# Rebalancing layer-2 products from the vector engine to GpSimd, with a four-deep product ring, a reordered step schedule, a split hidden-state load, and pooling scratch folded into h2

A Trainium2 kernel in raw Bass, reviewed for correctness before it was run.

## The reference

~~~python
import numpy as np
import jax
import jax.numpy as jnp
def _softmax(x, axis=-1):
    return jax.nn.softmax(x, axis=axis)
def _gelu(x):
    return jax.nn.gelu(x, approximate=True)
def _silu(x):
    return jax.nn.silu(x)
def _sigmoid(x):
    return jax.nn.sigmoid(x)
def _layernorm(x, axis=-1, eps=1e-05):
    m = jnp.mean(x, axis=axis, keepdims=True)
    v = jnp.var(x, axis=axis, keepdims=True)
    return (x - m) / jnp.sqrt(v + eps)
def _scatter_add(tgt, idx, src, axis=0):
    return tgt.at[idx].add(src)
def _segment_sum(src, seg, n):
    return jax.ops.segment_sum(src, seg, n)
kernel_name = 'mk_rec_standalone_d1_rec_r8_d2d4fa'
def setup_inputs(seed: int=0):
    np.random.seed(seed)
    _w = jnp.asarray
    def _rec_inputs():
        import jax
        import jax.numpy as jnp
        _rk = jax.random.key(seed)
        r_x = -0.000292821 + 1.00034 * jax.random.normal(jax.random.fold_in(_rk, 1), (512, 64, 64), jnp.float32)
        return r_x
    r_x = _rec_inputs()
    def _L0_rec_setup():
        import jax, jax.numpy as jnp
        import numpy as np
        B, F, D = (1024, 64, 64)
        key = jax.random.key(seed)
        ks = jax.random.split(key, 7)
        return {'x': jax.random.normal(ks[0], (B, F, D), dtype=jnp.float32), 'W1': jax.random.normal(ks[1], (F, F * F), dtype=jnp.float32) * 0.02, 'b1': jax.random.normal(ks[2], (F,), dtype=jnp.float32) * 0.02, 'W2': jax.random.normal(ks[3], (F, F * F), dtype=jnp.float32) * 0.02, 'b2': jax.random.normal(ks[4], (F,), dtype=jnp.float32) * 0.02, 'Wfc': jax.random.normal(ks[5], (1, 2 * F), dtype=jnp.float32) * 0.02, 'bfc': jax.random.normal(ks[6], (1,), dtype=jnp.float32) * 0.02}
    _L0_rec_all = _L0_rec_setup()
    _L0_rec_in = {k: v for k, v in _L0_rec_all.items() if k in ('W1', 'b1', 'W2', 'b2', 'Wfc', 'bfc')}
    del _L0_rec_all
    return {'r_x': r_x, 'L0_rec_W1': _L0_rec_in['W1'], 'L0_rec_b1': _L0_rec_in['b1'], 'L0_rec_W2': _L0_rec_in['W2'], 'L0_rec_b2': _L0_rec_in['b2'], 'L0_rec_Wfc': _L0_rec_in['Wfc'], 'L0_rec_bfc': _L0_rec_in['bfc']}
def reference(r_x, L0_rec_W1, L0_rec_b1, L0_rec_W2, L0_rec_b2, L0_rec_Wfc, L0_rec_bfc):
    import jax
    import jax.numpy as jnp
    def _L0_rec_ref(x, W1, b1, W2, b2, Wfc, bfc):
        import jax, jax.numpy as jnp
        import numpy as np
        B, F, D = (1024, 64, 64)
        b_, f0, d = x.shape
        x0 = x[:, :, None, :]
        h = x
        xs = []
        for W, b in ((W1, b1), (W2, b2)):
            z = (x0 * h[:, None, :, :]).reshape(b_, f0 * f0, d)
            h = jax.nn.relu(jnp.einsum('oc,bcd->bod', W, z) + b[None, :, None])
            xs.append(h)
        pooled = jnp.sum(jnp.concatenate(xs, axis=1), axis=2)
        return pooled @ Wfc.T + bfc
    y = _L0_rec_ref(r_x, L0_rec_W1, L0_rec_b1, L0_rec_W2, L0_rec_b2, L0_rec_Wfc, L0_rec_bfc)
    return y
_drawn_inputs = setup_inputs
def setup_inputs(seed=0):
    import zlib
    import numpy as np
    out = dict(_drawn_inputs(seed))
    spreads = {}
    factors = {'L0_rec_b2': 4.598}
    for name, (base, spread) in spreads.items():
        noise = np.random.default_rng([zlib.crc32(name.encode()), seed]).standard_normal(out[name].shape)
        drawn = base * np.exp(spread * noise) if base else spread * noise
        out[name] = jnp.asarray(drawn.astype(out[name].dtype))
    for name, factor in factors.items():
        out[name] = (out[name] * factor).astype(out[name].dtype)
    return out
~~~

## The kernel before

This version passed the check below.

~~~python
from contextlib import ExitStack
import numpy as np
import concourse.bass as bass
from concourse import mybir
ALU = mybir.AluOpType
ACT = mybir.ActivationFunctionType
F32 = mybir.dt.float32
P = 128
FEAT = 64
EMB = 64
BATCH = 512
TILE_B = 8
T = TILE_B * EMB
HALVES = 2
PAIRS = BATCH // (TILE_B * HALVES)
BLK = 4
NBLK = FEAT // BLK
MATCH = NBLK - 1
MAIN = MATCH * (NBLK // 2 - 1)
SPARE = MATCH * (NBLK // 2)
NSPARE = P - SPARE
SLOTS = 2 * BLK
DIAG = FEAT + FEAT // 2
C1 = BLK * BLK
C2 = SLOTS * BLK
KS = NBLK // 2 - 1
ORDER = [MATCH] + 2 * list(range(MATCH))
ORDER = ORDER[:1 + MATCH + 2 * KS]
XROWS = len(ORDER) * BLK
HROWS = (1 + MATCH + KS) * BLK
DVE_B = 3
V_RING = 3
G_RING = 2
DMA = 16
def partition_features():
    feats = np.zeros((P, SLOTS), np.int64)
    hblk = np.zeros(P, np.int64)
    four = np.arange(BLK)
    for n in range(MATCH):
        for k in range(1, KS + 1):
            p = n * KS + k - 1
            feats[p] = np.concatenate([(n + 2 * k) % MATCH * BLK + four, n * BLK + four])
            hblk[p] = (n + k) % MATCH
        feats[MAIN + n] = np.concatenate([MATCH * BLK + four, n * BLK + four])
        hblk[MAIN + n] = n
    for s in range(NSPARE):
        one, two = ORDER[s] * BLK, ORDER[s + NSPARE] * BLK
        feats[SPARE + s] = [one, one + 1, two, two + 1, one + 2, one + 3, two + 2, two + 3]
        hblk[SPARE + s] = MATCH
    return feats, hblk
def feature_order():
    return np.array([ORDER[r // BLK] * BLK + r % BLK for r in range(FEAT)])
def build(nc, x, w1, w1t, w2, bias, wfc, bfc, out):
    with ExitStack() as ctx:
        def sb(name, shape):
            return ctx.enter_context(nc.sbuf_tensor(name, shape, F32))
        def sem(name):
            return ctx.enter_context(nc.semaphore(name))
        xs = sb("xs", [P, 2, HALVES, SLOTS, T])
        hrep = sb("hrep", [P, HALVES, BLK, T])
        diag0 = sb("diag0", [DIAG, HALVES, T])
        diag1 = sb("diag1", [DIAG, HALVES, T])
        zv = sb("zv", [P, V_RING, HALVES, BLK, T])
        zg = sb("zg", [P, G_RING, HALVES, BLK, T])
        zd = sb("zd", [DIAG, HALVES, T])
        w1s = sb("w1s", [P, C1 + 1, FEAT])
        w2s = sb("w2s", [P, C2, FEAT])
        bias_s = sb("bias_s", [P, 2])
        wfc_s = sb("wfc_s", [P, 2, HALVES])
        bfc_s = sb("bfc_s", [HALVES, 1])
        h1 = sb("h1", [P, T])
        h2 = sb("h2", [P, T])
        unread = sb("unread", [P, 2, T])
        pooled = sb("pooled", [P, 2, PAIRS, TILE_B])
        out_s = sb("out_s", [HALVES, PAIRS * TILE_B])
        w1t_s = zg[:, 0, 0].rearrange("p b t -> p (b t)")[:, 0:(C1 + 1) * FEAT].rearrange(
            "p (c o) -> p c o", o=FEAT)
        operand = [[ctx.enter_context(nc.psum_tensor(f"operand{b}{h}", [P, T], F32))
                    for h in range(HALVES)] for b in range(DVE_B)]
        acc1 = ctx.enter_context(nc.psum_tensor("acc1", [P, T], F32))
        acc2 = ctx.enter_context(nc.psum_tensor("acc2", [P, T], F32))
        h_dram = nc.dram_tensor("h_scratch", [2, HALVES * HROWS, T], F32, kind="Internal").ap()
        weights_loaded = sem("weights_loaded")
        w1_loaded = sem("w1_loaded")
        w1_summed = sem("w1_summed")
        xa_loaded = [sem(f"xa_loaded{i}") for i in range(2)]
        xb_loaded = [sem(f"xb_loaded{i}") for i in range(2)]
        diag_loaded = sem("diag_loaded")
        operand_ready = sem("operand_ready")
        zv_ready = sem("zv_ready")
        zg_ready = sem("zg_ready")
        zd_ready = sem("zd_ready")
        zv_used = sem("zv_used")
        zg_used = sem("zg_used")
        zd_used = sem("zd_used")
        h1_ready = sem("h1_ready")
        h2_ready = sem("h2_ready")
        h1_pooled = sem("h1_pooled")
        h2_pooled = sem("h2_pooled")
        h1_stored = sem("h1_stored")
        h_loaded = [sem(f"h_loaded{h}") for h in range(HALVES)]
        final_ready = sem("final_ready")
        out_ready = sem("out_ready")
        out_stored = sem("out_stored")
        X_DMAS, DIAG_DMAS, STORE_DMAS, H_DMAS, W_DMAS = 5, 4, 4, 3, 4
        def v_units(phase, b):
            return phase * DVE_B + (b + 1)
        def halves(phase, b, h):
            return phase * (DVE_B * HALVES) + (b * HALVES + h + 1)
        def steps(eng, step):
            step(0, 0, 1)
            with eng.Fori(0, PAIRS // 2 - 2) as j:
                step(j * 2 + 1, 1, j + 2)
                step(j * 2 + 2, 0, j + 2)
            for s in range(PAIRS - 3, PAIRS):
                step(s, s % 2, (s + 1) // 2 + 1)
        def g_unit(s, n, parity):
            n -= 1 if is_last(s) else 0
            return s * 3 + n, (parity + n) % G_RING
        def is_last(s):
            return isinstance(s, int) and s == PAIRS - 1
        def last_phase(s):
            return s * 3 + (2 if is_last(s) else 3)
        block = ctx.enter_context(nc.Block())
        @block.sync
        def _(sp):
            def rows(tensor, index, row, dims, run=BLK):
                whole = tensor[index]
                return bass.AP(tensor=whole.tensor, offset=whole.offset + row * T,
                               ap=[[step * T, n] for step, n in dims] + [[1, run * T]])
            def load_x(g, parity, part):
                loaded = (xa_loaded, xb_loaded)[part][parity]
                dst = xs[:, parity, :, part * BLK:(part + 1) * BLK, :]
                k_step = 2 * BLK if part == 0 else 0
                for h in range(HALVES):
                    sp.dma_start(dst[0:MAIN, h].rearrange("p a t -> p (a t)"),
                                 rows(x, g, h * XROWS + BLK + k_step,
                                      [[BLK, MATCH], [k_step, KS]])).then_inc(loaded, DMA)
                    two = BLK // 2
                    sp.dma_start(dst[SPARE:P, h].rearrange("p (v f) t -> p v (f t)", v=2),
                                 rows(x, g, h * XROWS + part * two,
                                      [[BLK, NSPARE], [NSPARE * BLK, 2]], two)
                                 ).then_inc(loaded, DMA)
                row, step = (0, 0) if part == 0 else (BLK, BLK)
                sp.dma_start(dst[MAIN:SPARE].rearrange("p h a t -> p h (a t)"),
                             rows(x, g, row, [[step, MATCH], [XROWS, HALVES]])
                             ).then_inc(loaded, DMA)
            def load_diag(g):
                xg = x[g]
                for dst, odd in ((diag0, 0), (diag1, 1)):
                    sp.dma_start(dst[0:FEAT], xg[:, 0:FEAT, :].rearrange("h r t -> r h t")
                                 ).then_inc(diag_loaded, DMA)
                    sp.dma_start(dst[FEAT:DIAG], xg[:, odd:FEAT:2, :].rearrange("h r t -> r h t")
                                 ).then_inc(diag_loaded, DMA)
            def spread_h1(g, parity):
                sp.wait_ge(h1_ready, g + 1)
                for h in range(HALVES):
                    sp.dma_start(h_dram[parity, h * HROWS:h * HROWS + FEAT, :], h1[h * FEAT:(h + 1) * FEAT, :]
                                 ).then_inc(h1_stored, DMA)
                    sp.dma_start(h_dram[parity, h * HROWS + FEAT:(h + 1) * HROWS, :],
                                 h1[h * FEAT + BLK:h * FEAT + BLK + KS * BLK, :]
                                 ).then_inc(h1_stored, DMA)
            def load_h(g, parity, stored):
                sp.wait_ge(h1_stored, stored)
                dst = hrep[:, :, :, :].rearrange("p h b t -> p h (b t)")
                for h in range(HALVES):
                    for lo, hi, row, dims in ((0, MAIN, 2 * BLK, [[BLK, MATCH], [BLK, KS]]),
                                              (MAIN, SPARE, BLK, [[BLK, MATCH]]),
                                              (SPARE, P, 0, [[0, NSPARE]])):
                        sp.dma_start(dst[lo:hi, h], rows(h_dram, parity, h * HROWS + row, dims)
                                     ).then_inc(h_loaded[h], DMA)
            sp.dma_start(w1s[:, :, :], w1).then_inc(w1_loaded, DMA)
            sp.dma_start(w1t_s, w1t).then_inc(w1_loaded, DMA)
            load_diag(0)
            load_x(0, 0, 1)
            load_x(0, 0, 0)
            sp.dma_start(w2s[:, :, :], w2).then_inc(weights_loaded, DMA)
            sp.dma_start(bias_s[:, :], bias).then_inc(weights_loaded, DMA)
            sp.dma_start(wfc_s[:, :, :], wfc).then_inc(weights_loaded, DMA)
            sp.dma_start(bfc_s[:, :], bfc).then_inc(weights_loaded, DMA)
            load_x(1, 1, 1)
            load_x(1, 1, 0)
            sp.wait_ge(zd_ready, 1)
            load_diag(1)
            spread_h1(0, 0)
            load_h(0, 0, STORE_DMAS * DMA)
            def value(v):
                if not isinstance(v, int):
                    sp.compute_val(v)
                return v
            def step(s, parity, nth):
                if is_last(s):
                    return
                phase_done = value(halves(s * 3 + 1, DVE_B - 1, 1))
                g_low_done = value(s * 6 + 6)
                phases_done = value(halves(s * 3 + 3, DVE_B - 1, 1))
                g_phases_done = value(s * 6 + 8)
                stored = value((s + 2) * (STORE_DMAS * DMA))
                more = not (isinstance(s, int) and s + 2 >= PAIRS)
                if more:
                    sp.wait_ge(zd_ready, s + 2)
                    load_diag(s + 2)
                    sp.wait_ge(zv_ready, phase_done)
                    sp.wait_ge(zg_ready, g_low_done)
                    load_x(s + 2, parity, 0)
                spread_h1(s + 1, 1 - parity)
                sp.wait_ge(operand_ready, phases_done)
                sp.wait_ge(zg_ready, g_phases_done)
                load_h(s + 1, 1 - parity, stored)
                if more:
                    sp.wait_ge(zv_ready, phases_done)
                    load_x(s + 2, parity, 1)
            steps(sp, step)
            sp.wait_ge(out_ready, 1)
            sp.dma_start(out, out_s[:, :].rearrange("h (g b) -> h g b", b=TILE_B)
                         ).then_inc(out_stored, DMA)
            sp.wait_ge(out_stored, DMA)
        @block.scalar
        def _(act):
            def fill(phase, source, h_loads=None):
                for b in range(DVE_B):
                    for h in range(HALVES):
                        if b == 0 and h_loads is not None:
                            act.wait_ge(h_loaded[h], h_loads)
                        if not (isinstance(phase, int) and phase == 0):
                            act.wait_ge(zv_ready, halves(phase - 1, b, h))
                        act.copy(operand[b][h][:, :], source(b, h)).then_inc(operand_ready, 1)
            def relu(layer, source, dest):
                return act.activation(dest[:, :], source[:, :], ACT.Relu,
                                      bias=bias_s[:, layer:layer + 1])
            def pool_rows(layer, g, h, done):
                if not (isinstance(g, int) and g == 0):
                    act.wait_ge(done, g)
                for b in range(TILE_B):
                    cols = slice(b * EMB, (b + 1) * EMB)
                    last = act.activation(unread[:, layer, cols], h[:, cols], ACT.Copy,
                                          accum_out=pooled[:, layer, g, b:b + 1])
                last.then_inc(done, 1)
            def layer1_end(g, phase):
                act.wait_ge(zv_used, v_units(phase, DVE_B - 1))
                if not (isinstance(g, int) and g == 0):
                    act.wait_ge(h1_stored, g * (STORE_DMAS * DMA))
                relu(0, acc1, h1).then_inc(h1_ready, 1)
                act.wait_ge(h1_ready, g + 1)
                pool_rows(0, g, h1, h1_pooled)
            def layer2_end(phase):
                act.wait_ge(zv_used, v_units(phase, DVE_B - 1))
                relu(1, acc2, h2).then_inc(h2_ready, 1)
            def layer2_pool(g):
                act.wait_ge(h2_ready, g + 1)
                pool_rows(1, g, h2, h2_pooled)
            act.wait_ge(xb_loaded[0], X_DMAS * DMA)
            fill(0, lambda b, h: xs[:, 0, h, BLK + b, :])
            act.wait_ge(weights_loaded, W_DMAS * DMA)
            layer1_end(0, 0)
            def step(s, parity, nth):
                fill(s * 3 + 1, lambda b, h: hrep[:, h, b, :], (s + 1) * (H_DMAS * DMA))
                first = isinstance(s, int) and s == 0
                if not first:
                    layer2_end(s * 3)
                if not is_last(s):
                    act.wait_ge(xb_loaded[1 - parity], nth * (X_DMAS * DMA))
                    fill(s * 3 + 2, lambda b, h: xs[:, 1 - parity, h, BLK + b, :])
                if not first:
                    layer2_pool(s - 1)
                fill(last_phase(s), lambda b, h: hrep[:, h, b, :])
                if not is_last(s):
                    layer1_end(s + 1, s * 3 + 2)
            steps(act, step)
            layer2_end(last_phase(PAIRS - 1))
            layer2_pool(PAIRS - 1)
            act.wait_ge(final_ready, 1)
            act.activation(out_s[:, :], acc1[0:HALVES, 0:PAIRS * TILE_B], ACT.Identity,
                           bias=bfc_s[:, :]).then_inc(out_ready, 1)
        @block.vector
        def _(dve):
            def products(phase, parity, part):
                for b in range(DVE_B):
                    if not (isinstance(phase, int) and phase == 0):
                        dve.wait_ge(zv_used, v_units(phase - 1, b))
                    for h in range(HALVES):
                        dve.wait_ge(operand_ready, halves(phase, b, h))
                        dve.tensor_tensor(
                            zv[:, b, h, :, :], xs[:, parity, h, part * BLK:(part + 1) * BLK, :],
                            operand[b][h][:, :].unsqueeze(1).broadcast_to((P, BLK, T)),
                            ALU.mult).then_inc(zv_ready, 1)
            dve.wait_ge(w1_loaded, 2 * DMA)
            dve.tensor_tensor(w1s[:, :, :], w1s[:, :, :], w1t_s, ALU.add).then_inc(w1_summed, 1)
            dve.wait_ge(xa_loaded[0], X_DMAS * DMA)
            products(0, 0, 0)
            def step(s, parity, nth):
                products(s * 3 + 1, parity, 0)
                if not is_last(s):
                    dve.wait_ge(xa_loaded[1 - parity], nth * (X_DMAS * DMA))
                    products(s * 3 + 2, 1 - parity, 0)
                products(last_phase(s), parity, 1)
            steps(dve, step)
        @block.gpsimd
        def _(pool):
            def products(number, buffer, parity, part, value):
                if not (isinstance(number, int) and number < G_RING):
                    pool.wait_ge(zg_used, number - (G_RING - 1))
                for h in range(HALVES):
                    pool.tensor_tensor(
                        zg[:, buffer, h, :, :], xs[:, parity, h, part * BLK:(part + 1) * BLK, :],
                        value(h).unsqueeze(1).broadcast_to((P, BLK, T)), ALU.mult
                    ).then_inc(zg_ready, 1)
            def diagonal(g):
                pool.wait_ge(diag_loaded, (g + 1) * (DIAG_DMAS * DMA))
                if not (isinstance(g, int) and g == 0):
                    pool.wait_ge(zd_used, g)
                pool.tensor_tensor(zd[:, :, :], diag0[:, :, :], diag1[:, :, :], ALU.mult
                                   ).then_inc(zd_ready, 1)
            pool.wait_ge(xa_loaded[0], X_DMAS * DMA)
            pool.wait_ge(xb_loaded[0], X_DMAS * DMA)
            diagonal(0)
            pool.wait_ge(w1_summed, 1)
            products(0, 0, 0, 0, lambda h: xs[:, 0, h, SLOTS - 1, :])
            diagonal(1)
            def step(s, parity, nth):
                if not is_last(s):
                    pool.wait_ge(xa_loaded[1 - parity], nth * (X_DMAS * DMA))
                    pool.wait_ge(xb_loaded[1 - parity], nth * (X_DMAS * DMA))
                    products(*g_unit(s, 1, parity), 1 - parity, 0,
                             lambda h: xs[:, 1 - parity, h, SLOTS - 1, :])
                for h in range(HALVES):
                    pool.wait_ge(h_loaded[h], (s + 1) * (H_DMAS * DMA))
                for part in range(2):
                    products(*g_unit(s, 2 + part, parity), parity, part,
                             lambda h: hrep[:, h, BLK - 1, :])
                if not (isinstance(s, int) and s + 2 >= PAIRS):
                    diagonal(s + 2)
            steps(pool, step)
        @block.tensor
        def _(pe):
            def chunk(acc, weights, z, first, last):
                rows = z(0).shape[0]
                for h in range(HALVES):
                    mm = pe.matmul(acc[h * FEAT:(h + 1) * FEAT, :], weights[0:rows], z(h),
                                   start=first, stop=last)
                return mm
            def unit(acc, weights, z, first, last):
                for a in range(BLK):
                    mm = chunk(acc, weights[:, a], lambda h: z[:, h, a, :],
                               first and a == 0, last and a == BLK - 1)
                return mm
            def from_vector(phase, b, acc, weights, first=False, last=False):
                pe.wait_ge(zv_ready, halves(phase, b, 1))
                unit(acc, weights[:, b * BLK:(b + 1) * BLK], zv[:, b], first, last
                     ).then_inc(zv_used, 1)
            def from_gpsimd(number, buffer, acc, weights):
                pe.wait_ge(zg_ready, number * HALVES + HALVES)
                unit(acc, weights[:, (BLK - 1) * BLK:BLK * BLK], zg[:, buffer], False, False
                     ).then_inc(zg_used, 1)
            def layer1(phase, number, buffer):
                from_vector(phase, 0, acc1, w1s)
                from_vector(phase, 1, acc1, w1s)
                from_gpsimd(number, buffer, acc1, w1s)
                from_vector(phase, 2, acc1, w1s, last=True)
            def diagonal(g):
                pe.wait_ge(zd_ready, g + 1)
                if not (isinstance(g, int) and g == 0):
                    pe.wait_ge(h1_ready, g)
                chunk(acc1, w1s[0:DIAG, C1], lambda h: zd[:, h, :], True, False
                      ).then_inc(zd_used, 1)
            pe.wait_ge(w1_summed, 1)
            diagonal(0)
            layer1(0, 0, 0)
            pe.wait_ge(weights_loaded, W_DMAS * DMA)
            def step(s, parity, nth):
                if not is_last(s):
                    diagonal(s + 1)
                if not (isinstance(s, int) and s == 0):
                    pe.wait_ge(h2_ready, s)
                low, high = w2s[:, 0:C1], w2s[:, C1:C2]
                for b in range(DVE_B):
                    from_vector(s * 3 + 1, b, acc2, low, first=b == 0)
                if not is_last(s):
                    layer1(s * 3 + 2, *g_unit(s, 1, parity))
                from_vector(last_phase(s), 0, acc2, high)
                from_gpsimd(*g_unit(s, 2, parity), acc2, low)
                from_vector(last_phase(s), 1, acc2, high)
                from_gpsimd(*g_unit(s, 3, parity), acc2, high)
                from_vector(last_phase(s), 2, acc2, high, last=True)
            steps(pe, step)
            pe.wait_ge(h1_pooled, PAIRS)
            pe.wait_ge(h2_pooled, PAIRS)
            for layer in range(2):
                mm = pe.matmul(acc1[0:HALVES, 0:PAIRS * TILE_B], wfc_s[:, layer, :],
                               pooled[:, layer, :, :].rearrange("p g b -> p (g b)"),
                               start=(layer == 0), stop=(layer == 1))
            mm.then_inc(final_ready, 1)
def lay_out(r_x, W1, b1, W2, b2, Wfc, bfc):
    feats, hblk = partition_features()
    order = feature_order()
    tiles = r_x.reshape(PAIRS, HALVES, TILE_B, FEAT, EMB).transpose(0, 1, 3, 2, 4)
    tiles = tiles.reshape(PAIRS, HALVES, NBLK, BLK, T)
    x = tiles[:, :, ORDER].reshape(PAIRS, HALVES, XROWS, T)
    W1 = W1.reshape(FEAT, FEAT, FEAT)[order]
    W2 = W2.reshape(FEAT, FEAT, FEAT)[order]
    w1 = np.zeros((P, C1 + 1, FEAT), W1.dtype)
    w1t = np.zeros_like(w1)
    for b in range(BLK):
        for a in range(BLK):
            i, j = feats[:, a], feats[:, BLK + b]
            use = (np.arange(P) < SPARE) | (i // BLK == j // BLK)
            c = b * BLK + a
            w1[use, c] = W1[:, i, j].T[use]
            w1t[use, c] = W1[:, j, i].T[use]
    i = np.concatenate([order, order[0::2]])
    j = np.concatenate([order, order[1::2]])
    w1[:DIAG, C1] = W1[:, i, j].T
    w1t[FEAT:DIAG, C1] = W1[:, j, i].T[FEAT:]
    w2 = np.zeros((P, C2, FEAT), W2.dtype)
    for s in range(SLOTS):
        for b in range(BLK):
            c = (s // BLK) * C1 + b * BLK + s % BLK
            w2[:, c] = W2[:, feats[:, s], hblk * BLK + b].T
    bias = np.tile(np.stack([b1[order], b2[order]], axis=1), (HALVES, 1))
    wfc = np.zeros((P, 2, HALVES), Wfc.dtype)
    for h in range(HALVES):
        wfc[h * FEAT:(h + 1) * FEAT, :, h] = Wfc[0].reshape(2, FEAT)[:, order].T
    return {"x": x, "w1": w1, "w1t": w1t, "w2": w2, "bias": bias, "wfc": wfc,
            "bfc": np.tile(bfc.reshape(1, 1), (HALVES, 1))}
def kernel(r_x, L0_rec_W1, L0_rec_b1, L0_rec_W2, L0_rec_b2, L0_rec_Wfc, L0_rec_bfc):
    import concourse.bacc as bacc
    from concourse.bass_utils import run_bass_kernel_spmd
    given = (r_x, L0_rec_W1, L0_rec_b1, L0_rec_W2, L0_rec_b2, L0_rec_Wfc, L0_rec_bfc)
    arrays = {n: np.ascontiguousarray(a) for n, a in lay_out(*map(np.asarray, given)).items()}
    nc = bacc.Bacc("TRN2", target_bir_lowering=False, num_devices=1)
    args = [nc.dram_tensor(n, a.shape, F32, kind="ExternalInput").ap() for n, a in arrays.items()]
    out = nc.dram_tensor("out", (BATCH, 1), F32, kind="ExternalOutput").ap()
    build(nc, *args, out.rearrange("(g h b) o -> h g (b o)", h=HALVES, b=TILE_B))
    result = run_bass_kernel_spmd(nc, [arrays], core_ids=[0])
    return result.results[0]["out"]
~~~

## The change

The change moves one of the vector engine's nine products per step to GpSimd, leaving eight for the vector engine and four for GpSimd. The `zv` ring grows to four buffers so the vector engine can run further ahead of the matmuls. To make room, the `unread` scratch is dropped and the pooling copies write into `h2`. The hidden-state replica is loaded in two parts (values 0–2, then value 3), so its next load can start before GpSimd finishes with the last value, and step 0 runs its layer-1 work first.

~~~diff
--- before.py
+++ after.py
@@ -27,11 +27,12 @@
 ORDER = [MATCH] + 2 * list(range(MATCH))
 ORDER = ORDER[:1 + MATCH + 2 * KS]
 XROWS = len(ORDER) * BLK
 HROWS = (1 + MATCH + KS) * BLK
-DVE_B = 3
-V_RING = 3
+OPERANDS = 3
+V_RING = 4
 G_RING = 2
+V_STEP, G_STEP = 8, 4
 DMA = 16
 def partition_features():
     feats = np.zeros((P, SLOTS), np.int64)
     hblk = np.zeros(P, np.int64)
@@ -69,15 +70,14 @@
         wfc_s = sb("wfc_s", [P, 2, HALVES])
         bfc_s = sb("bfc_s", [HALVES, 1])
         h1 = sb("h1", [P, T])
         h2 = sb("h2", [P, T])
-        unread = sb("unread", [P, 2, T])
         pooled = sb("pooled", [P, 2, PAIRS, TILE_B])
         out_s = sb("out_s", [HALVES, PAIRS * TILE_B])
         w1t_s = zg[:, 0, 0].rearrange("p b t -> p (b t)")[:, 0:(C1 + 1) * FEAT].rearrange(
             "p (c o) -> p c o", o=FEAT)
         operand = [[ctx.enter_context(nc.psum_tensor(f"operand{b}{h}", [P, T], F32))
-                    for h in range(HALVES)] for b in range(DVE_B)]
+                    for h in range(HALVES)] for b in range(OPERANDS)]
         acc1 = ctx.enter_context(nc.psum_tensor("acc1", [P, T], F32))
         acc2 = ctx.enter_context(nc.psum_tensor("acc2", [P, T], F32))
         h_dram = nc.dram_tensor("h_scratch", [2, HALVES * HROWS, T], F32, kind="Internal").ap()
         weights_loaded = sem("weights_loaded")
@@ -98,30 +98,55 @@
         h1_pooled = sem("h1_pooled")
         h2_pooled = sem("h2_pooled")
         h1_stored = sem("h1_stored")
         h_loaded = [sem(f"h_loaded{h}") for h in range(HALVES)]
+        h3_loaded = sem("h3_loaded")
         final_ready = sem("final_ready")
         out_ready = sem("out_ready")
         out_stored = sem("out_stored")
         X_DMAS, DIAG_DMAS, STORE_DMAS, H_DMAS, W_DMAS = 5, 4, 4, 3, 4
-        def v_units(phase, b):
-            return phase * DVE_B + (b + 1)
-        def halves(phase, b, h):
-            return phase * (DVE_B * HALVES) + (b * HALVES + h + 1)
+        H3_DMAS = 4
+        LOW, ONE, HIGH = "low", "one", "high"
+        V_VALUES = {LOW: 2, ONE: 3, HIGH: 3}
+        def is_last(s):
+            return isinstance(s, int) and s == PAIRS - 1
+        def order(s):
+            if isinstance(s, int) and s <= 0:
+                return (ONE,) if s < 0 else (ONE, LOW, HIGH)
+            return (LOW, HIGH) if is_last(s) else (LOW, ONE, HIGH)
+        def in_step(s, kind, b):
+            before = order(s)[:order(s).index(kind)]
+            return sum(V_VALUES[k] for k in before) + b
+        def v_unit(s, kind, b):
+            if isinstance(s, int) and s < 0:
+                return b
+            return s * V_STEP + (V_VALUES[ONE] + in_step(s, kind, b))
+        def v_buffer(s, kind, b):
+            assert V_STEP % V_RING == 0 and G_STEP % G_RING == 0
+            if isinstance(s, int) and s < 0:
+                return b
+            return (V_VALUES[ONE] + in_step(s, kind, b)) % V_RING
+        def v_before(s, kind, b):
+            for k in reversed(order(s)[:order(s).index(kind)]):
+                if b < V_VALUES[k]:
+                    return v_unit(s, k, b)
+            if isinstance(s, int) and s <= 0:
+                return None if s < 0 else v_unit(-1, ONE, b)
+            return v_unit(s - 1, HIGH, b)
+        def g_unit(s, n):
+            if isinstance(s, int) and s < 0:
+                return 0, 0
+            n += 0 if is_last(s) else 1
+            return s * G_STEP + n, n % G_RING
+        def made(unit, h=HALVES - 1):
+            return unit * HALVES + (h + 1)
         def steps(eng, step):
             step(0, 0, 1)
             with eng.Fori(0, PAIRS // 2 - 2) as j:
                 step(j * 2 + 1, 1, j + 2)
                 step(j * 2 + 2, 0, j + 2)
             for s in range(PAIRS - 3, PAIRS):
                 step(s, s % 2, (s + 1) // 2 + 1)
-        def g_unit(s, n, parity):
-            n -= 1 if is_last(s) else 0
-            return s * 3 + n, (parity + n) % G_RING
-        def is_last(s):
-            return isinstance(s, int) and s == PAIRS - 1
-        def last_phase(s):
-            return s * 3 + (2 if is_last(s) else 3)
         block = ctx.enter_context(nc.Block())
         @block.sync
         def _(sp):
             def rows(tensor, index, row, dims, run=BLK):
@@ -159,17 +184,29 @@
                                  ).then_inc(h1_stored, DMA)
                     sp.dma_start(h_dram[parity, h * HROWS + FEAT:(h + 1) * HROWS, :],
                                  h1[h * FEAT + BLK:h * FEAT + BLK + KS * BLK, :]
                                  ).then_inc(h1_stored, DMA)
-            def load_h(g, parity, stored):
-                sp.wait_ge(h1_stored, stored)
-                dst = hrep[:, :, :, :].rearrange("p h b t -> p h (b t)")
+            def load_h(parity):
+                first = BLK - 1
                 for h in range(HALVES):
                     for lo, hi, row, dims in ((0, MAIN, 2 * BLK, [[BLK, MATCH], [BLK, KS]]),
                                               (MAIN, SPARE, BLK, [[BLK, MATCH]]),
                                               (SPARE, P, 0, [[0, NSPARE]])):
-                        sp.dma_start(dst[lo:hi, h], rows(h_dram, parity, h * HROWS + row, dims)
+                        sp.dma_start(hrep[lo:hi, h, 0:first, :].rearrange("p b t -> p (b t)"),
+                                     rows(h_dram, parity, h * HROWS + row, dims, first)
                                      ).then_inc(h_loaded[h], DMA)
+            def load_h3(parity):
+                b = BLK - 1
+                for h in range(HALVES):
+                    sp.dma_start(hrep[0:MAIN, h, b, :],
+                                 rows(h_dram, parity, h * HROWS + 2 * BLK + b,
+                                      [[BLK, MATCH], [BLK, KS]], 1)).then_inc(h3_loaded, DMA)
+                sp.dma_start(hrep[MAIN:SPARE, :, b, :],
+                             rows(h_dram, parity, BLK + b, [[BLK, MATCH], [HROWS, HALVES]], 1)
+                             ).then_inc(h3_loaded, DMA)
+                sp.dma_start(hrep[SPARE:P, :, b, :],
+                             rows(h_dram, parity, b, [[0, NSPARE], [HROWS, HALVES]], 1)
+                             ).then_inc(h3_loaded, DMA)
             sp.dma_start(w1s[:, :, :], w1).then_inc(w1_loaded, DMA)
             sp.dma_start(w1t_s, w1t).then_inc(w1_loaded, DMA)
             load_diag(0)
             load_x(0, 0, 1)
@@ -182,119 +219,133 @@
             load_x(1, 1, 0)
             sp.wait_ge(zd_ready, 1)
             load_diag(1)
             spread_h1(0, 0)
-            load_h(0, 0, STORE_DMAS * DMA)
+            sp.wait_ge(h1_stored, STORE_DMAS * DMA)
+            load_h(0)
+            load_h3(0)
             def value(v):
                 if not isinstance(v, int):
                     sp.compute_val(v)
                 return v
             def step(s, parity, nth):
                 if is_last(s):
                     return
-                phase_done = value(halves(s * 3 + 1, DVE_B - 1, 1))
-                g_low_done = value(s * 6 + 6)
-                phases_done = value(halves(s * 3 + 3, DVE_B - 1, 1))
-                g_phases_done = value(s * 6 + 8)
+                more = not (isinstance(s, int) and s + 2 >= PAIRS)
+                v_low_made = value(made(v_unit(s, LOW, 1)))
+                v_high_filled = value(made(v_unit(s, HIGH, 2)))
+                g_low2_made, g_low3_made, g_high_made = (
+                    value(made(g_unit(s, n)[0])) for n in (1, 2, 3))
                 stored = value((s + 2) * (STORE_DMAS * DMA))
-                more = not (isinstance(s, int) and s + 2 >= PAIRS)
                 if more:
                     sp.wait_ge(zd_ready, s + 2)
                     load_diag(s + 2)
-                    sp.wait_ge(zv_ready, phase_done)
-                    sp.wait_ge(zg_ready, g_low_done)
+                spread_h1(s + 1, 1 - parity)
+                sp.wait_ge(h1_stored, stored)
+                sp.wait_ge(operand_ready, v_high_filled)
+                sp.wait_ge(zg_ready, g_low2_made)
+                load_h(1 - parity)
+                if more:
+                    sp.wait_ge(zv_ready, v_low_made)
+                    sp.wait_ge(zg_ready, g_low3_made)
                     load_x(s + 2, parity, 0)
-                spread_h1(s + 1, 1 - parity)
-                sp.wait_ge(operand_ready, phases_done)
-                sp.wait_ge(zg_ready, g_phases_done)
-                load_h(s + 1, 1 - parity, stored)
+                sp.wait_ge(zg_ready, g_high_made)
+                load_h3(1 - parity)
                 if more:
-                    sp.wait_ge(zv_ready, phases_done)
+                    sp.wait_ge(zv_ready, v_high_filled)
                     load_x(s + 2, parity, 1)
             steps(sp, step)
             sp.wait_ge(out_ready, 1)
             sp.dma_start(out, out_s[:, :].rearrange("h (g b) -> h g b", b=TILE_B)
                          ).then_inc(out_stored, DMA)
             sp.wait_ge(out_stored, DMA)
         @block.scalar
         def _(act):
-            def fill(phase, source, h_loads=None):
-                for b in range(DVE_B):
+            def fill(s, kind, source, h_loads=None):
+                for b in range(V_VALUES[kind]):
                     for h in range(HALVES):
                         if b == 0 and h_loads is not None:
                             act.wait_ge(h_loaded[h], h_loads)
-                        if not (isinstance(phase, int) and phase == 0):
-                            act.wait_ge(zv_ready, halves(phase - 1, b, h))
+                        if v_before(s, kind, b) is not None:
+                            act.wait_ge(zv_ready, made(v_before(s, kind, b), h))
                         act.copy(operand[b][h][:, :], source(b, h)).then_inc(operand_ready, 1)
             def relu(layer, source, dest):
                 return act.activation(dest[:, :], source[:, :], ACT.Relu,
                                       bias=bias_s[:, layer:layer + 1])
             def pool_rows(layer, g, h, done):
-                if not (isinstance(g, int) and g == 0):
-                    act.wait_ge(done, g)
                 for b in range(TILE_B):
                     cols = slice(b * EMB, (b + 1) * EMB)
-                    last = act.activation(unread[:, layer, cols], h[:, cols], ACT.Copy,
+                    last = act.activation(h2[:, cols], h[:, cols], ACT.Copy,
                                           accum_out=pooled[:, layer, g, b:b + 1])
                 last.then_inc(done, 1)
-            def layer1_end(g, phase):
-                act.wait_ge(zv_used, v_units(phase, DVE_B - 1))
-                if not (isinstance(g, int) and g == 0):
-                    act.wait_ge(h1_stored, g * (STORE_DMAS * DMA))
+            def layer1_end(s):
+                act.wait_ge(zv_used, v_unit(s, ONE, 2) + 1)
+                if not (isinstance(s, int) and s < 0):
+                    act.wait_ge(h1_stored, (s + 1) * (STORE_DMAS * DMA))
                 relu(0, acc1, h1).then_inc(h1_ready, 1)
-                act.wait_ge(h1_ready, g + 1)
-                pool_rows(0, g, h1, h1_pooled)
-            def layer2_end(phase):
-                act.wait_ge(zv_used, v_units(phase, DVE_B - 1))
+                act.wait_ge(h1_ready, s + 2)
+                if not (isinstance(s, int) and s < 1):
+                    act.wait_ge(h2_pooled, s)
+                if not (isinstance(s, int) and s < 0):
+                    act.wait_ge(h1_pooled, s + 1)
+                pool_rows(0, s + 1, h1, h1_pooled)
+            def layer2_end(s):
+                act.wait_ge(zv_used, v_unit(s, HIGH, 2) + 1)
+                act.wait_ge(h1_pooled, s + (1 if is_last(s) else 2))
                 relu(1, acc2, h2).then_inc(h2_ready, 1)
-            def layer2_pool(g):
-                act.wait_ge(h2_ready, g + 1)
-                pool_rows(1, g, h2, h2_pooled)
+            def layer2_pool(s):
+                act.wait_ge(h2_ready, s + 1)
+                pool_rows(1, s, h2, h2_pooled)
             act.wait_ge(xb_loaded[0], X_DMAS * DMA)
-            fill(0, lambda b, h: xs[:, 0, h, BLK + b, :])
+            fill(-1, ONE, lambda b, h: xs[:, 0, h, BLK + b, :])
             act.wait_ge(weights_loaded, W_DMAS * DMA)
-            layer1_end(0, 0)
             def step(s, parity, nth):
-                fill(s * 3 + 1, lambda b, h: hrep[:, h, b, :], (s + 1) * (H_DMAS * DMA))
                 first = isinstance(s, int) and s == 0
-                if not first:
-                    layer2_end(s * 3)
+                for kind in order(s):
+                    if kind == LOW:
+                        fill(s, LOW, lambda b, h: hrep[:, h, b, :], (s + 1) * (H_DMAS * DMA))
+                        if not first:
+                            layer2_end(s - 1)
+                    if kind == ONE:
+                        act.wait_ge(xb_loaded[1 - parity], nth * (X_DMAS * DMA))
+                        fill(s, ONE, lambda b, h: xs[:, 1 - parity, h, BLK + b, :])
+                        if first:
+                            layer1_end(-1)
+                    if kind == HIGH:
+                        if not first:
+                            layer2_pool(s - 1)
+                        fill(s, HIGH, lambda b, h: hrep[:, h, b, :])
                 if not is_last(s):
-                    act.wait_ge(xb_loaded[1 - parity], nth * (X_DMAS * DMA))
-                    fill(s * 3 + 2, lambda b, h: xs[:, 1 - parity, h, BLK + b, :])
-                if not first:
-                    layer2_pool(s - 1)
-                fill(last_phase(s), lambda b, h: hrep[:, h, b, :])
-                if not is_last(s):
-                    layer1_end(s + 1, s * 3 + 2)
+                    layer1_end(s)
             steps(act, step)
-            layer2_end(last_phase(PAIRS - 1))
+            layer2_end(PAIRS - 1)
             layer2_pool(PAIRS - 1)
             act.wait_ge(final_ready, 1)
             act.activation(out_s[:, :], acc1[0:HALVES, 0:PAIRS * TILE_B], ACT.Identity,
                            bias=bfc_s[:, :]).then_inc(out_ready, 1)
         @block.vector
         def _(dve):
-            def products(phase, parity, part):
-                for b in range(DVE_B):
-                    if not (isinstance(phase, int) and phase == 0):
-                        dve.wait_ge(zv_used, v_units(phase - 1, b))
+            def products(s, kind, parity):
+                lo = BLK if kind == HIGH else 0
+                for b in range(V_VALUES[kind]):
+                    unit, buffer = v_unit(s, kind, b), v_buffer(s, kind, b)
+                    if not (isinstance(unit, int) and unit < V_RING):
+                        dve.wait_ge(zv_used, unit - (V_RING - 1))
                     for h in range(HALVES):
-                        dve.wait_ge(operand_ready, halves(phase, b, h))
+                        dve.wait_ge(operand_ready, made(unit, h))
                         dve.tensor_tensor(
-                            zv[:, b, h, :, :], xs[:, parity, h, part * BLK:(part + 1) * BLK, :],
+                            zv[:, buffer, h, :, :], xs[:, parity, h, lo:lo + BLK, :],
                             operand[b][h][:, :].unsqueeze(1).broadcast_to((P, BLK, T)),
                             ALU.mult).then_inc(zv_ready, 1)
             dve.wait_ge(w1_loaded, 2 * DMA)
             dve.tensor_tensor(w1s[:, :, :], w1s[:, :, :], w1t_s, ALU.add).then_inc(w1_summed, 1)
             dve.wait_ge(xa_loaded[0], X_DMAS * DMA)
-            products(0, 0, 0)
+            products(-1, ONE, 0)
             def step(s, parity, nth):
-                products(s * 3 + 1, parity, 0)
-                if not is_last(s):
-                    dve.wait_ge(xa_loaded[1 - parity], nth * (X_DMAS * DMA))
-                    products(s * 3 + 2, 1 - parity, 0)
-                products(last_phase(s), parity, 1)
+                for kind in order(s):
+                    if kind == ONE:
+                        dve.wait_ge(xa_loaded[1 - parity], nth * (X_DMAS * DMA))
+                    products(s, kind, 1 - parity if kind == ONE else parity)
             steps(dve, step)
         @block.gpsimd
         def _(pool):
             def products(number, buffer, parity, part, value):
@@ -310,25 +361,29 @@
                 if not (isinstance(g, int) and g == 0):
                     pool.wait_ge(zd_used, g)
                 pool.tensor_tensor(zd[:, :, :], diag0[:, :, :], diag1[:, :, :], ALU.mult
                                    ).then_inc(zd_ready, 1)
+            def from_x(parity):
+                return lambda h: xs[:, parity, h, SLOTS - 1, :]
+            def from_h(b):
+                return lambda h: hrep[:, h, b, :]
+            diagonal(0)
+            pool.wait_ge(w1_summed, 1)
             pool.wait_ge(xa_loaded[0], X_DMAS * DMA)
             pool.wait_ge(xb_loaded[0], X_DMAS * DMA)
-            diagonal(0)
-            pool.wait_ge(w1_summed, 1)
-            products(0, 0, 0, 0, lambda h: xs[:, 0, h, SLOTS - 1, :])
+            products(*g_unit(-1, 0), 0, 0, from_x(0))
             diagonal(1)
             def step(s, parity, nth):
                 if not is_last(s):
                     pool.wait_ge(xa_loaded[1 - parity], nth * (X_DMAS * DMA))
                     pool.wait_ge(xb_loaded[1 - parity], nth * (X_DMAS * DMA))
-                    products(*g_unit(s, 1, parity), 1 - parity, 0,
-                             lambda h: xs[:, 1 - parity, h, SLOTS - 1, :])
+                    products(*g_unit(s, 0), 1 - parity, 0, from_x(1 - parity))
                 for h in range(HALVES):
                     pool.wait_ge(h_loaded[h], (s + 1) * (H_DMAS * DMA))
-                for part in range(2):
-                    products(*g_unit(s, 2 + part, parity), parity, part,
-                             lambda h: hrep[:, h, BLK - 1, :])
+                products(*g_unit(s, 1), parity, 0, from_h(2))
+                pool.wait_ge(h3_loaded, (s + 1) * (H3_DMAS * DMA))
+                products(*g_unit(s, 2), parity, 0, from_h(3))
+                products(*g_unit(s, 3), parity, 1, from_h(3))
                 if not (isinstance(s, int) and s + 2 >= PAIRS):
                     diagonal(s + 2)
             steps(pool, step)
         @block.tensor
@@ -343,46 +398,50 @@
                 for a in range(BLK):
                     mm = chunk(acc, weights[:, a], lambda h: z[:, h, a, :],
                                first and a == 0, last and a == BLK - 1)
                 return mm
-            def from_vector(phase, b, acc, weights, first=False, last=False):
-                pe.wait_ge(zv_ready, halves(phase, b, 1))
-                unit(acc, weights[:, b * BLK:(b + 1) * BLK], zv[:, b], first, last
-                     ).then_inc(zv_used, 1)
-            def from_gpsimd(number, buffer, acc, weights):
-                pe.wait_ge(zg_ready, number * HALVES + HALVES)
-                unit(acc, weights[:, (BLK - 1) * BLK:BLK * BLK], zg[:, buffer], False, False
+            def from_vector(s, kind, b, acc, weights, first=False, last=False):
+                pe.wait_ge(zv_ready, made(v_unit(s, kind, b)))
+                unit(acc, weights[:, b * BLK:(b + 1) * BLK], zv[:, v_buffer(s, kind, b)],
+                     first, last).then_inc(zv_used, 1)
+            def from_gpsimd(s, n, b, acc, weights):
+                number, buffer = g_unit(s, n)
+                pe.wait_ge(zg_ready, made(number))
+                unit(acc, weights[:, b * BLK:(b + 1) * BLK], zg[:, buffer], False, False
                      ).then_inc(zg_used, 1)
-            def layer1(phase, number, buffer):
-                from_vector(phase, 0, acc1, w1s)
-                from_vector(phase, 1, acc1, w1s)
-                from_gpsimd(number, buffer, acc1, w1s)
-                from_vector(phase, 2, acc1, w1s, last=True)
+            def layer1(s):
+                from_vector(s, ONE, 0, acc1, w1s)
+                from_gpsimd(s, 0, 3, acc1, w1s)
+                from_vector(s, ONE, 1, acc1, w1s)
+                from_vector(s, ONE, 2, acc1, w1s, last=True)
             def diagonal(g):
                 pe.wait_ge(zd_ready, g + 1)
                 if not (isinstance(g, int) and g == 0):
                     pe.wait_ge(h1_ready, g)
                 chunk(acc1, w1s[0:DIAG, C1], lambda h: zd[:, h, :], True, False
                       ).then_inc(zd_used, 1)
             pe.wait_ge(w1_summed, 1)
             diagonal(0)
-            layer1(0, 0, 0)
+            layer1(-1)
             pe.wait_ge(weights_loaded, W_DMAS * DMA)
             def step(s, parity, nth):
                 if not is_last(s):
                     diagonal(s + 1)
-                if not (isinstance(s, int) and s == 0):
-                    pe.wait_ge(h2_ready, s)
                 low, high = w2s[:, 0:C1], w2s[:, C1:C2]
-                for b in range(DVE_B):
-                    from_vector(s * 3 + 1, b, acc2, low, first=b == 0)
-                if not is_last(s):
-                    layer1(s * 3 + 2, *g_unit(s, 1, parity))
-                from_vector(last_phase(s), 0, acc2, high)
-                from_gpsimd(*g_unit(s, 2, parity), acc2, low)
-                from_vector(last_phase(s), 1, acc2, high)
-                from_gpsimd(*g_unit(s, 3, parity), acc2, high)
-                from_vector(last_phase(s), 2, acc2, high, last=True)
+                for kind in order(s):
+                    if kind == LOW:
+                        if not (isinstance(s, int) and s == 0):
+                            pe.wait_ge(h2_ready, s)
+                        from_vector(s, LOW, 0, acc2, low, first=True)
+                        from_vector(s, LOW, 1, acc2, low)
+                    if kind == ONE:
+                        layer1(s)
+                from_gpsimd(s, 1, 2, acc2, low)
+                from_vector(s, HIGH, 0, acc2, high)
+                from_gpsimd(s, 2, 3, acc2, low)
+                from_vector(s, HIGH, 1, acc2, high)
+                from_gpsimd(s, 3, 3, acc2, high)
+                from_vector(s, HIGH, 2, acc2, high, last=True)
             steps(pe, step)
             pe.wait_ge(h1_pooled, PAIRS)
             pe.wait_ge(h2_pooled, PAIRS)
             for layer in range(2):
~~~

## The check

The check is the build for the chip, then a run in the instruction-level simulator with its race detector on. The run must end, and the outputs must be finite and agree with the reference within bounds. The ways it can end:

A. it passes
B. a data race: two accesses to the same memory (SBUF, PSUM or DRAM) that nothing orders, a PSUM bank conflict among them
C. a semaphore race: a wait that different increments can meet, or an increment or clear that is not ordered with a wait and can change what the wait sees
D. deadlock or hang: instructions wait on each other for ever, whether the build finds the cycle, the simulator stops, or the run times out
E. NaN or inf turns up in an output or on the way
F. wrong values: finite, but they differ from the reference by more than the check allows
G. a read of memory that was never written or still holds another tile's data, or an access out of bounds
H. the build refuses the kernel: no space, an operand or instruction that the hardware rules do not allow, or a check of the builder such as low-precision accumulation
I. the chip stops the program with an error

## The review, before the run

**SBUF space.** `zv` grows to 65,536 B per partition and `unread` (4,096 B) goes.
- The total is xs 65,536 + hrep 16,384 + diag0/diag1 8,192 + zv 65,536 + zg 32,768 + zd 4,096 + w1s 4,352 + w2s 8,192 + h1/h2/pooled 6,144 + out_s 1,024, plus under 100 for the small tiles. That is about 212,320 B.
- The Trainium skill's SBUF page gives 224 − 16, or about 208 KiB. It fits with about 500 B to spare, so this is the tightest number in the change.
- PSUM stays at 6 + 2 = 8 banks.

**Unit numbering.**
- `v_unit` gives 0–2 for the prologue. Step 0 gives ONE 3–5, LOW 6–7, HIGH 8–10. Step s≥1 gives LOW 8s+3..4, ONE 8s+5..7, HIGH 8s+8..10. Step 31 gives 251–255. There is no gap.
- ACT, DVE and PE all walk `order(s)`, so `operand_ready`, `zv_ready` and `zv_used` rise in unit order.
- Apart from step 0's lookups of the prologue's ONE, the only cross-step lookups are HIGH, whose offset is 5 in step 0 and in every loop step, so symbolic `s - 1` is right when it is 0.
- GpSimd numbers are 0, then 4s+1..4s+4, then 125–127 in step 31. PE consumes them in that order.

**Rings.**
- `zv_used >= unit - 3` frees buffer unit%4. `zg_used >= number - 1` frees number%2. Both buffer formulas equal the unit modulo the ring, since 8 and 4 divide evenly.
- `w1t_s` inside `zg` is still guarded by `w1_summed`.

**Operand banks.** `v_before` finds the last user of bank b. After a two-value LOW, bank 2 correctly falls through to ONE in step 0, and to the previous HIGH in the other steps.

**hrep.**
- `load_h` overwrites values 0–2 after `operand_ready` covers HIGH (ACT's reads) and `g_low2_made` (GpSimd's read of value 2).
- `load_h3` overwrites value 3 after `g_high_made`. The regions are disjoint.
- The old strided x loads already relied on exact overlap checking, because they ran while the gap between halves was being read.
- Source rows peak at 8+56+24+3 = 91, below HROWS = 92. Shapes match.
- `h3_loaded` gets 4×16 per step against a wait of (s+1)·64. No later increment precedes the wait.

**h_dram.** A buffer is rewritten two steps later. By then SP has waited on GpSimd units that themselves waited on `h_loaded` and `h3_loaded`.

**xs.** Part 0 reloads after LOW's products and `g_low3_made`. Part 1 reloads after `g_high_made` and HIGH's last product, which also covers ACT's fills from slots 4–6 and GpSimd's slot 7.

**h2 as scratch** was the most suspicious place.
- ACT order in a normal step is `layer2_end(s-1)`, `layer2_pool(s-1)`, `layer1_end(s)`. Junk therefore never lands between the layer-2 relu and its pooling.
- `h2_pooled >= s` and `h1_pooled >= s+1` or `s+2` match the counts then reached.
- `layer2_end(31)` lacks an explicit wait on `layer2_pool(30)`, since step 31 has no `layer1_end`.
- It does wait for `zv_used` = 256. That needs PE's last unit, DVE's last product and ACT's last HIGH copy, which ACT issued after that pooling.
- The old code already let one `last.then_inc` vouch for eight activations, so in-order completion carries this chain.

**Deadlock.**
- `layer2_end(s-1)` needs HIGH(s-1), hence GpSimd's value-3 units, hence `load_h3(s-1)` from SP step s-2. That waits only on GpSimd work of step s-2.
- `spread_h1(s+1)` needs `layer1_end(s)`, which needs ONE(s). PE reaches ONE after LOW(s), released by `layer2_end(s-1)`, and ACT runs that before filling ONE(s).
- Step 0 fills ONE, then runs `layer1_end(-1)`, then LOW, which needs the `load_h(0)` that this enables. No cycle.

**PSUM accumulation.** `acc1` starts at `diagonal` after `h1_ready`. `acc2` starts at LOW 0 after `h2_ready`. They are separate banks.

**Math.** LOW values 0,1 (DVE) and 2,3 (GpSimd), and HIGH 0–2 (DVE) and 3 (GpSimd), each meet their matching weight columns exactly once. Layer 1 uses 0–2 plus 3. Only the summation order changes.

**Pooling totals.** Both semaphores reach 32.

Least trusted: the SBUF margin, then the last `layer2_end` over `h2`.

A 86%, B 5%, C 1%, D 2%, E 0.5%, F 1.5%, G 0.5%, H 3%, I 0.5%.

Forecast: A.

## The result

The version passed the check.

## Why

The pass agrees with the code at each risky place. What follows is a reading of that code. No run with a wait removed is shown, so the slips below are not run.

**Space.** The tiles come to about 212,320 B per partition. The Trainium skill's SBUF page leaves 224 − 16, or about 208 KiB. Keeping `unread` (4,096 B) beside `V_RING = 4` would have gone past that figure.

**Numbering.** Step 0 runs `(ONE, LOW, HIGH)`, later steps `(LOW, ONE, HIGH)`, and step 31 `(LOW, HIGH)`. The vector units are 0–2, then 3–10 in step 0, then eight per step to 250 at the end of step 30, then 251–255. Apart from step 0's lookup of the prologue's ONE, only HIGH is looked up across steps. Its offset inside a step is 5 in both full orders, so the first loop trip finds step 0's units correctly. Looking up LOW or ONE of step 0 from a symbolic step would have used the wrong order and the wrong number.

**Rings.** `dve.wait_ge(zv_used, unit - (V_RING - 1))` frees the buffer with the same number modulo four, and PE consumes in unit order. GpSimd numbers end at 125–127, and `n % G_RING` equals the number modulo two because `G_STEP` is even.

**The split hidden-state load.** Values 0–2 of `hrep` are overwritten only after two waits.
- `sp.wait_ge(operand_ready, v_high_filled)` covers ACT's copies.
- `sp.wait_ge(zg_ready, g_low2_made)` covers GpSimd's read of value 2.

The second is not implied by the rest. `h1_stored` reaches back through `layer1_end(s)` to GpSimd unit 4s+1 only, and value 2 is read by unit 4s+2. Without that wait a data race would have been possible. Value 3 is read by GpSimd alone and is held by `g_high_made`.

**`h2` as scratch.** Two waits and the code order keep the junk from the layer-1 pooling apart from live layer-2 data.
- `act.wait_ge(h2_pooled, s)` stands before the junk is written.
- `act.wait_ge(h1_pooled, s + (1 if is_last(s) else 2))` stands before the layer-2 relu.
- The code order places `layer2_end(s - 1)`, `layer2_pool(s - 1)` and `layer1_end(s)` in that sequence.

Had the junk landed between the relu and its pooling, layer 2 would have pooled layer-1 values. At the end, `layer2_end(31)` has no explicit wait for `layer2_pool(30)`. Its wait for `zv_used` = 256 goes through PE's last unit and DVE's last product to ACT's last HIGH copy, which stands after that pooling.

**`h1` in step 0.** `layer1_end(-1)` now follows `fill(0, ONE)`, so `layer1_end(0)`'s wait for ONE no longer reaches past the group-0 pooling that reads `h1`. The fills between them do. HIGH's first copy waits for `zv_ready` of unit 6, which needs ACT's own LOW copy, issued after that pooling.

**Deadlock in step 0.** In code order `layer1_end(-1)` stands before the LOW fill. Were LOW first, the LOW fill would wait for `h_loaded`. That needs `spread_h1(0)`, which needs `h1_ready` from a `layer1_end(-1)` standing later on the same engine. The swapped order avoids this.

**Sums.** LOW takes 0 and 1 on DVE and 2 and 3 on GpSimd. HIGH takes 0–2 and 3. Each meets its own four weight columns once.

**Not settled.** One pass gives no allocator figure, no error size and no timing. It does not show how the race detector treats two instructions of one engine with no semaphore between them, so it does not show how much of the `layer2_end(31)` and `h1` chains it needed.

## On a chip

The pass leaves open whether the `h1` and `h2` reuse that rests on ACT instructions finishing in order (one `last.then_inc` for eight activations, and a later copy vouching for an earlier pooling) holds on silicon; the skill's TensorE page calls the ScalarE queue strict FIFO, but nothing shown runs this chain on a chip. Whether moving a product to GpSimd saves time is likewise not shown.

## The review in hindsight

The forecast was right. What decided it was tracing `h2` in its second role with actual counts, and following `zv_used` = 256 back to ACT's last HIGH copy when `layer2_end(31)` turned out to have no direct wait. The space sum, which left out the removed `unread`, closed the other serious doubt.

There are two real flaws, neither of which changes the outcome. The review followed `h2` but not `h1`, although moving `layer1_end(-1)` behind `fill(0, ONE)` weakened one of the orderings on `h1` in step 0. The code closes it through the LOW and HIGH fills, and that should have been checked.

The deadlock part also says of `load_h3` that it "waits only on GpSimd work of step s-2". SP issues in order, so that load also stands behind the waits on `h1_stored`, `operand_ready` and `zv_ready` above it. Those belong to step s-2 as well, so no cycle follows, but the word "only" was not earned.

## What to carry to other kernels

When a scratch tile is folded into a live buffer, list every writer and reader of that buffer in engine order, and find the wait or the chain between each pair, the last trip included. When a load is split so that part of it starts earlier, give each part a wait on every engine that reads that part. When one step's internal order is changed, recount every cross-step lookup with that step's own offsets, and check again which earlier instructions each old wait still reaches.
